# A change to a kernel

A Trainium2 kernel in raw Bass. Each change is traced through the code before it is run; then its result is given, and at the end why.

## The inputs

From the reference program:

~~~python
kernel_name = 'mk_adaln_d2_jaxref_r8_ab4df4'
~~~

The reference program's inputs, by name, type and shape:

~~~text
L0_attn_x: float32 [4, 1024, 128]
L0_attn_Wi: float32 [512, 128]
L0_attn_conv_w: float32 [256, 1, 4]
L0_attn_conv_b: float32 [256]
L0_attn_Wx: float32 [96, 256]
L0_attn_Wdt: float32 [256, 64]
L0_attn_bdt: float32 [256]
L0_attn_A_log: float32 [256, 16]
L0_attn_Dp: float32 [256]
L0_attn_Wo: float32 [128, 256]
L0_ffn_router_w: float32 [8, 128]
L0_ffn_w_gate: float32 [8, 256, 128]
L0_ffn_w_up: float32 [8, 256, 128]
L0_ffn_w_down: float32 [8, 128, 256]
L0_c: float32 [4, 128]
L0_wmod: float32 [128, 768]
L1_attn_W_in: float32 [128, 772]
L1_attn_conv_w: float32 [512, 4]
L1_attn_conv_b: float32 [512]
L1_attn_dt_bias: float32 [4]
L1_attn_A_log: float32 [4]
L1_attn_D: float32 [4]
L1_attn_rms_w: float32 [256]
L1_attn_W_out: float32 [256, 128]
L1_attn_ln_g: float32 [128]
L1_attn_ln_b: float32 [128]
L1_ffn_gate_w: float32 [8, 128]
L1_ffn_gate_b: float32 [8]
L1_ffn_expert_bias: float32 [8]
L1_ffn_w1: float32 [8, 128, 512]
L1_ffn_b1: float32 [8, 512]
L1_ffn_w2: float32 [8, 512, 128]
L1_ffn_b2: float32 [8, 128]
L1_c: float32 [4, 128]
L1_wmod: float32 [128, 768]
~~~

## The kernel

This version passes the check below. Parts that the changes do not touch are left out, as marked.

~~~python
from contextlib import ExitStack
import concourse.bass as bass
from concourse import mybir
ALU = mybir.AluOpType
ACT = mybir.ActivationFunctionType
F32 = mybir.dt.float32
BF16 = mybir.dt.bfloat16
F16 = mybir.dt.float16
AX = mybir.AxisListType.X
P = 128
NBATCH = 4
SEQ = 1024
# ... lines 13 to 15 left out
COL = 512
NCOL = SEQ // COL
TAPS = 4
PAD = TAPS - 1
# ... lines 20 to 22 left out
HALVES = D_IN // P
N0 = 16
RANK = 64
# ... lines 26 to 38 left out
               "fetched3 fetched4 fetched5 fetched6 fetched7 stored0 stored1")
ROUTE_SEMS = "step chosen_done counted marked taken split spot_step"
def mamba(nc, a, m):
    UNITS = 2 * N0
    TOTAL = NBATCH * UNITS
    BS, CS, BUS, HS, DS, XS = 4, 5, 5, 6, 5, 3
    LEAD = 3
    on_pool = lambda g: g % UNITS % 3 == 2
    vector_products = [0]
    pool_products = [0]
    for g in range(TOTAL):
        vector_products.append(vector_products[-1] + (0 if on_pool(g) else 2))
        pool_products.append(pool_products[-1] + (1 if on_pool(g) else 0))
    Z, XP = (5, 6, 8, 11), (4, 7, 10, 13)
    Z_SILU, X_SILU, LOW, V, SOFT, SUM, U = 12, 14, 16, 18, 23, 25, 27
    GATE, OUT, COUNT = (18, 1), (22, 2), (24, 5)
    MOMENTS, ROOT, SHIFT, HAT, TURN, BACK, LOGITS = 14, 15, 16, 25, (27, 29), (28, 30), 31
    CHAIN = 8
    halves = [(j, c) for c in range(NCOL) for j in range(HALVES)]
    half_of = lambda g: g % UNITS // N0
    kept_by_pool = lambda g: half_of(g) == 0 and on_pool(g)
    kept_by_act = lambda g: half_of(g) == 0 and not on_pool(g)
    act_kept, pool_kept = [0], [0]
# ... lines 62 to 68 stand in the diff
    ROWS, STORE_ROWS, LOAD_ROWS, WEIGH_OUT, FIRST_MOD, LAYER1 = 3, 11, 13, 17, 9, 4
    BLOCKS = 12
    CLEARED, FIRST_MOMENTS = 1, 2 + BT + 6
    SCALED = FIRST_MOMENTS + 2
    TAPPED = SCALED + TAPS
    DIAGONAL = TAPPED + HALVES
    OTHER_MOMENTS = DIAGONAL + TILES - BT + 6
    SHIFTED = OTHER_MOMENTS + 1
    MODULATED = SHIFTED + 7
    SILU_C, FIRST_ROOT, DECAY0, OTHER_ROOT, DECAY1 = 1, 3, 4, 6, 7
    def pieces(b, s):
        out = []
        if b == 0:
            if s == FIRST_MOD:
                out += [("columns", 0, 0)]
            if s == FIRST_LOW:
# ... lines 85 to 90 stand in the diff
        if s in Z:
            out += [("z", b, Z.index(s))]
        if b + 1 < NBATCH:
            if s in XP:
                out += [("x", b + 1, XP.index(s))]
            if LOW <= s < LOW + 2:
# ... lines 97 to 102 stand in the diff
            out += [("back", b - 1, BACK.index(s))]
        return out
    early_keys = [("turn", 0, 0), ("x", 0, 0), ("x", 0, 1), ("turn", 0, 1), ("low", 0, 0), ("v", 0, 0), ("v", 0, 1),
                  ("turn", 1, 0), ("turn", 1, 1), ("x", 0, 2), ("x", 0, 3), ("mod", 0, 0), ("mod", 0, 1), ("mod", 0, 2)]
    place, placed = {}, {}
    for key in early_keys:
        place[key] = len(place)
    for b in range(NBATCH):
        for s in range(UNITS):
            placed[b, s] = len(place)
            for key in pieces(b, s):
                place[key] = len(place)
    read = lambda *key: place[key] + 1
    with ExitStack() as ctx:
        sb = lambda name, shape, dt=F32: ctx.enter_context(nc.sbuf_tensor("ma_" + name, shape, dt))
        sem = lambda name: m.kept.enter_context(nc.semaphore("ma_" + name))
        y_ps = ctx.enter_context(nc.psum_tensor("y_ps", [P, HALVES, COL], F32))
        decay = [ctx.enter_context(nc.psum_tensor(f"decay_ps{i}", [P, COL], F32)) for i in range(DS)]
        piece = ctx.enter_context(nc.psum_tensor("piece_ps", [P, COL], F32))
        x_at = [sb(f"xp{i}", [P, HALVES, COL]) for i in range(XS)]
        xp = lambda b, c: x_at[(NCOL * b + c) % XS]
        sz = sb("sz", [P, HALVES, SEQ])
        delta = [sb(f"delta{r}", [P, HALVES, SEQ]) for r in range(2)]
        u = [sb(f"u{r}", [P, HALVES, SEQ]) for r in range(2)]
        low = sb("low", [RANK + 2 * N0, SEQ])
        row_b = [sb(f"row_b{i}", [P, COL]) for i in range(BS)]
        row_c = [sb(f"row_c{i}", [P, COL]) for i in range(CS)]
        bu = [sb(f"bu{i}", [P, HALVES, COL]) for i in range(BUS)]
        h = [sb(f"h{i}", [P, HALVES, COL]) for i in range(HS)]
        carry = sb("carry", [P, HALVES, N0])
        cT, scT = sb("cT", [P, 2, NBATCH]), sb("scT", [P, 2, NBATCH])
        dp0, rms = sb("dp0", [P, HALVES]), sb("rms", [P, HALVES])
        wo = sb("wo", [P, NBATCH, HALVES, P])
        hat = sb("hat", [P, BT, P])
        mean, var, shift = (sb(n, [P, BT]) for n in ("mean", "var", "shift"))
        rows = [nc.dram_tensor(f"bc_rows{b}", (2 * N0, SEQ), F32).ap() for b in range(NBATCH)]
        first_x, mod_loaded, taps_loaded, x_loaded, rest_loaded = (
# ... lines 140 to 150 stand in the diff
        loaded_b = [sem(f"loaded_b{i}") for i in range(BS)]
        loaded_c = [sem(f"loaded_c{i}") for i in range(CS)]
        block = ctx.enter_context(nc.Block())
        col = lambda c: slice(c * COL, (c + 1) * COL)
        both = lambda row: row[:].unsqueeze(1).broadcast_to([P, HALVES, COL])
        flat = lambda t: t[:].rearrange("p j t -> p (j t)")
        cw0, cw1 = (flat(delta[1])[:, i * TAPS * D_IN:(i + 1) * TAPS * D_IN].rearrange("p (k d) -> p k d", k=TAPS)
                    for i in range(2))
        wmod = [flat(u[1])[:, l * 6 * P:(l + 1) * 6 * P] for l in range(2)]
        win0, wout_raw = (flat(u[1])[:, 12 * P + i * D_IN:12 * P + (i + 1) * D_IN] for i in range(2))
        wout_raw = wout_raw.rearrange("p (j n) -> p j n", j=HALVES)
        modulation = m.gate[0:NBATCH].rearrange("b l g n d -> b (l g n) d")[:, 0:BLOCKS + 2, :]
        by_layer = modulation[:, 0:BLOCKS, :].rearrange("b (l j) d -> b l j d", l=2)
        ln_rows = m.lng_gate[0:NBATCH, 0:2, :]
        size = m.lnb_gate[0:NBATCH].rearrange("b (l g) d -> b l g d", l=2)
        xn = [h[0], h[HS - 1]]
        xn = [t[:].rearrange("p j (t d) -> p (j t) d", d=P) for t in xn]
        mean0, rstd0, tmp0, shift0 = m.weight[:, 0, :], m.weight[:, 1, :], m.mx[0][:, 0, :], m.mx[0][:, 1, :]
        first_banks = {("turn", 0, 0): (y_ps[:, 0, :], None), ("x", 0, 0): (decay[0][:], None),
                       ("x", 0, 1): (decay[1][:], None), ("turn", 0, 1): (decay[2][:], None),
                       ("low", 0, 0): (decay[3][:], None), ("v", 0, 0): (decay[4][:], None),
                       ("v", 0, 1): (piece[:], None), ("turn", 1, 0): (y_ps[:, 0, :], ("turn", 0, 0)),
                       ("turn", 1, 1): (y_ps[:, 1, :], None), ("x", 0, 2): (piece[:], ("v", 0, 1)),
                       ("x", 0, 3): (y_ps[:, 0, :], ("turn", 1, 0)), ("mod", 0, 0): (y_ps[:, 1, :], ("turn", 1, 1)),
                       ("mod", 0, 1): (piece[:], ("x", 0, 2)), ("mod", 0, 2): (y_ps[:, 0, :], ("x", 0, 3))}
        last_use = [("x", 0, 0), ("x", 0, 1), ("turn", 0, 1), ("low", 0, 0), ("v", 0, 0)]
        bank_of = lambda key: first_banks[key][0] if key in first_banks else piece[:]
        def delta_ready(engine, b, c):
# ... lines 179 to 185 stand in the diff
                sp.wait_ge(piece_read, read("low", b, NCOL - 1))
                sp.dma_start(rows[b], low[RANK:RANK + 2 * N0, :]).then_inc(stored, 16)
            def store_half(c):
                sp.wait_ge(piece_read, read("low", 0, c))
                sp.dma_start(rows[0][:, col(c)], low[RANK:RANK + 2 * N0, col(c)]).then_inc(stored, 16)
            def load_b(g):
                b, c, n = g // UNITS, half_of(g), g % N0
                if g < UNITS and n == 0:
                    sp.wait_ge(stored, 16 * (c + 1))
                elif g % UNITS == 0:
                    sp.wait_ge(stored, 16 * (b + 2))
                if g >= BS:
                    sp.wait_ge(bu_done, g - BS + 1)
                sp.dma_start(row_b[g % BS][:], rows[b][2 * n, col(c)].partition_broadcast(P)).then_inc(loaded_b[g % BS], 16)
            def load_c(g):
                b, c, n = g // UNITS, half_of(g), g % N0
                if g >= CS:
                    before = g - CS
                    sp.wait_ge(product_done, vector_products[before + 1])
                    if pool_products[before + 1]:
                        sp.wait_ge(pool_product_done, pool_products[before + 1])
                sp.dma_start(row_c[g % CS][:], rows[b][2 * n + 1, col(c)].partition_broadcast(P)
                             ).then_inc(loaded_c[g % CS], 16)
            def store_rows(b):
                sp.wait_ge(piece_read, read("back", b, 1))
# ... lines 211 to 228 left out
            load(m.ident[:], a["ident"], mod_loaded)
# ... lines 230 to 272 left out
            for g in range(TOTAL):
                b, s = g // UNITS, g % UNITS
                if g == FIRST_LOW + 4:
# ... lines 276 to 298 left out
        def _(pe):
            def project(bank, weights, b, c, taps):
                for k in taps:
                    mm = pe.matmul(bank, weights(k), m.hT[:, b, c * COL + k:c * COL + k + COL],
                                   start=(k == taps[0]), stop=(k == taps[-1]))
                return mm
            def wait_x(b, c):
                if b + c == 0:
                    pe.wait_ge(piece_read, read("x", 0, 1))
                else:
                    pe.wait_ge(silu_done, 2 * b + c)
            def columns(bank, l):
                for g in range(2):
                    for j in range(2):
                        mm = pe.matmul(bank[:, (2 * g + j) * NBATCH:(2 * g + j + 1) * NBATCH],
                                       wmod[l][:, (3 * g + j) * P:(3 * g + j + 1) * P], scT[:, l, :], start=True, stop=True)
                return mm
            def make(key, bank):
                kind, b, i = key
                if kind == "turn":
# ... lines 319 to 323 left out
                    for t in range(BT // 2):
                        mm = pe.transpose(bank[:, t * P:(t + 1) * P], source[:, i * (BT // 2) + t, :], m.ident[:])
                elif kind == "hat":
                    pe.wait_ge(hat_done, BT * (b + 2) + (i + 1) * (BT // 2))
                    for t in range(BT // 2):
                        mm = pe.transpose(bank[:, t * P:(t + 1) * P], hat[:, i * (BT // 2) + t, :], m.ident[:])
                elif kind == "back":
                    for t in range(i * (BT // 2), (i + 1) * (BT // 2)):
                        mm = pe.transpose(bank[:, t % (BT // 2) * P:(t % (BT // 2) + 1) * P],
                                          m.hT[:, b, PAD + t * P:PAD + (t + 1) * P], m.ident[:])
                elif kind == "x":
                    j, c = halves[i]
                    pe.wait_ge(piece_read, read("turn", b, c))
                    mm = project(bank, lambda k: m.wc0[:, k, j * P:(j + 1) * P], b, c, range(TAPS))
                elif kind == "z":
                    j, c = halves[i]
                    mm = project(bank, lambda k: m.wz0[:, j * P:(j + 1) * P], b, c, [PAD])
                elif kind == "low":
                    wait_x(b, i)
                    for j in range(HALVES):
                        mm = pe.matmul(bank[0:RANK + 2 * N0, :], m.wx[:, j, :], xp(b, i)[:, j, :], start=(j == 0),
                                       stop=(j == 1))
                elif kind == "v":
# ... lines 347 to 352 stand in the diff
                    for l in range(2):
                        mm = pe.matmul(bank[0:NBATCH, l * 2 * P:(l + 1) * 2 * P], scT[:, l, :], wmod[l][:, COL:6 * P],
                                       start=True, stop=True)
                else:
                    l = i // 2
                    mm = pe.matmul(bank[0:NBATCH, :], scT[:, l, :], wmod[l][:, 0:COL], start=True, stop=True)
                mm.then_inc(piece_done, 1)
            def skip(b, c):
                if b + c > 0:
                    pe.wait_ge(yg_done, 2 * b + c)
                else:
                    pe.wait_ge(piece_read, read("mod", 0, 2))
                    pe.wait_ge(prep, DIAGONAL)
                wait_x(b, c)
                for j in range(HALVES):
                    pe.matmul(y_ps[:, j, :], m.diagD0[:, j, :], xp(b, c)[:, j, :], start=True, stop=True)
            def add_state(g):
                if g % N0 == 0:
                    skip(g // UNITS, half_of(g))
                for j in range(HALVES):
                    if on_pool(g):
                        pe.wait_ge(pool_product_done, pool_products[g + 1])
                    else:
                        pe.wait_ge(product_done, vector_products[g] + j + 1)
                    mm = pe.matmul(y_ps[:, j, :], m.ident[:], h[g % HS][:, j, :], start=False, stop=True,
                                   skip_group_check=True)
                mm.then_inc(acc_done, 1)
            def project_out(b, c):
# ... lines 381 to 383 left out
                if c == 0:
                    pe.wait_ge(piece_read, placed[b, OUT[0]])
                elif b == 0:
                    pe.wait_ge(piece_read, placed[1, OUT[1]])
# ... lines 388 to 395 left out
            def logits(b):
                pe.wait_ge(piece_read, read("back", b, 1))
# ... lines 398 to 405 left out
            pe.wait_ge(mod_loaded, 48)
            columns(y_ps[:, 1, :], 0).then_inc(mod_done, 1)
            for key in early_keys:
                bank, before = first_banks[key]
                if before is not None:
                    pe.wait_ge(piece_read, read(*before))
                if key == ("x", 0, 0):
                    pe.wait_ge(prep, CLEARED)
                    pe.wait_ge(prep, TAPPED)
                if key == ("turn", 1, 1):
                    pe.wait_ge(prep, SCALED)
                if key == ("low", 0, 0):
                    pe.wait_ge(taps_loaded, 16 * 8)
                if key == ("mod", 0, 0):
                    pe.wait_ge(rest_loaded, 16 * 13)
                make(key, bank)
            for b in range(NBATCH):
                for s in range(UNITS):
                    if s == OUT[0]:
                        project_out(b, 0)
                    if b > 0 and s == OUT[1]:
                        project_out(b - 1, 1)
                    for key in pieces(b, s):
                        pe.wait_ge(piece_read, place[key])
                        if b > 0 and s == (XP[0] if b + 1 < NBATCH else Z[0]):
                            pe.wait_ge(x_done, 2 * (b - 1) + 2)
                        if s in (FIRST_TURN[3], TURN[0]):
                            pe.wait_ge(x_done, 2 * b + 1)
                        make(key, piece[:])
                    if b > 0 and s == LOGITS:
                        logits(b - 1)
                    if b * UNITS + s >= 2:
                        add_state(b * UNITS + s - 2)
            add_state(TOTAL - 2)
            add_state(TOTAL - 1)
            project_out(NBATCH - 1, 1)
        @block.scalar
        def _(act):
            def soften(b, c):
                r = b % 2
                act.wait_ge(piece_read, read("v", b, 2 * c + 1))
                act.activation(u[r][:, :, col(c)], u[r][:, :, col(c)], ACT.Exp, scale=-1.0).then_inc(soft_step, 1)
            def soften_log(b, c):
                r = b % 2
                act.wait_ge(soft_step, 2 * b + c + 1)
                act.activation(u[r][:, :, col(c)], u[r][:, :, col(c)], ACT.Ln, bias=1.0).then_inc(ln_done, 1)
            def read_piece(key):
                kind, b, i = key
                bank = bank_of(key)
                act.wait_ge(piece_done, place[key] + 1)
                if kind in ("turn", "hat"):
                    sub = int(kind == "hat")
                    ins = act.activation(m.hT[:, b, PAD + i * COL:PAD + (i + 1) * COL], bank, ACT.Identity,
                                         bias=m.shift[:, 0, sub, b:b + 1], scale=m.scale[:, 0, sub, b:b + 1])
                elif kind == "back":
                    ins = act.activation(hat[:, i * (BT // 2):(i + 1) * (BT // 2), :],
                                         bank.rearrange("p (t d) -> p t d", t=BT // 2), ACT.Copy)
                elif kind == "x":
                    j, c = halves[i]
                    if 2 * b + c >= XS:
                        act.wait_ge(u_done, 2 * b + c - XS + 1)
                    ins = act.activation(xp(b, c)[:, j, :], bank, ACT.Identity if b + c > 0 else ACT.Silu,
                                         bias=m.cb0[:, j:j + 1])
                elif kind == "z":
                    j, c = halves[i]
                    ins = act.activation(sz[:, j, col(c)], bank, ACT.Copy)
                elif kind == "low":
                    if b > 0:
                        act.wait_ge(stored, 16 * (b + 1))
                    ins = act.activation(low[:, col(i)], bank[0:RANK + 2 * N0, :], ACT.Copy)
                elif kind == "v":
                    j, c = halves[i]
                    r = b % 2
                    if b == 1:
                        act.wait_ge(pool_prep, 10)
                    if b > 1:
# ... lines 482 to 487 stand in the diff
                    ins = act.activation(m.scale[:, 1], columns[:, :, 1, :], ACT.Identity, bias=1.0)
                elif i == 1:
                    two = bank[0:NBATCH, :].rearrange("b (l n d) -> b l n d", l=2, n=2)
                    act.activation(modulation[:, 4:6, :], two[:, 0], ACT.Copy)
                    ins = act.activation(modulation[:, 10:12, :], two[:, 1], ACT.Copy)
                else:
                    l = i // 2
                    ins = act.activation(modulation[:, 6 * l:6 * l + 4, :],
                                         bank[0:NBATCH, :].rearrange("b (n d) -> b n d", n=4), ACT.Copy)
                ins.then_inc(piece_read, 1)
            def state_decay(g, j):
                b, c, n = g // UNITS, half_of(g), g % N0
                s = 2 * g + j
                if n == 0 and j == 0:
                    delta_ready(act, b, c)
                if s == 0:
                    act.wait_ge(pool_prep, 1)
                if s < DS:
                    act.wait_ge(piece_read, read(*last_use[s]))
                else:
                    before, side = (s - DS) // 2, (s - DS) % 2
                    if on_pool(before):
# ... lines 510 to 512 left out
                    if kept_by_act(before):
                        act.activation(carry[:, side, before % N0:before % N0 + 1], decay[s % DS][:, COL - 1:COL], ACT.Copy
                                       ).then_inc(act_carry, 1)
                        act.wait_ge(act_carry, act_kept[before] + side + 1)
                act.activation(decay[s % DS][:], delta[b % 2][:, j, col(c)], ACT.Exp, scale=m.negA0[:, j, n:n + 1]
# ... lines 518 to 523 left out
            def make_hat(b, t):
                if t == 0:
# ... lines 526 to 528 left out
                    else:
                        act.wait_ge(piece_done, read("turn", 3, 1))
                act.activation(hat[:, t, :], m.X[:, b * BT + t, :], ACT.Identity, bias=shift[:, t:t + 1],
                               scale=var[:, t:t + 1]).then_inc(hat_done, 1)
            def make_first_hat(b, t):
                if t == 0:
                    act.wait_ge(prep, SHIFTED)
                    if b == 3:
                        act.wait_ge(piece_done, read("turn", 2, 1))
# ... lines 538 to 572 left out
            act.wait_ge(piece_read, read("x", 0, 3))
            xs = xp(0, 1)
            act.activation(xs[:], xs[:], ACT.Silu).then_inc(silu_done, 1)
            act.preload_act_table_set("natural_log_exp_and_others")
            for b in range(NBATCH):
                more = b + 1 < NBATCH
                for s in range(UNITS):
# ... lines 580 to 596 left out
                    if more and s == X_SILU:
                        act.wait_ge(piece_read, read("x", b + 1, 3))
                        for c in range(NCOL):
                            xs = xp(b + 1, c)
                            act.activation(xs[:], xs[:], ACT.Silu).then_inc(silu_done, 1)
                        act.preload_act_table_set("natural_log_exp_and_others")
                    if s == Z_SILU:
                        act.wait_ge(piece_read, read("z", b, 3))
                        for c in range(NCOL):
                            z = sz[:, :, col(c)]
                            act.activation(z, z, ACT.Silu).then_inc(z_silu_done, 1)
                        act.preload_act_table_set("natural_log_exp_and_others")
                    if b == 0 and s == ROWS:
                        act.wait_ge(rest_loaded, 16 * 13)
                        act.activation(m.negA1[:], m.negA1[:], ACT.Exp).then_inc(act_prep, 1)
                    if b == 0 and s == FIRST_SOFT:
                        soften(0, 1)
                    if b == 0 and s == FIRST_SOFT + 1:
                        soften_log(0, 1)
                    if more and s == SOFT:
                        for c in range(NCOL):
                            soften(b + 1, c)
                    if more and SOFT < s <= SOFT + 2:
# ... lines 620 to 629 stand in the diff
                pool.tensor_tensor(u[r][:, :, col(c)], delta[r][:, :, col(c)], xp(b, c)[:], ALU.mult).then_inc(u_done, 1)
            def make_bu(g):
                b, c = g // UNITS, half_of(g)
                pool.wait_ge(loaded_b[g % BS], 16 * (g // BS + 1))
                pool.wait_ge(u_done, 2 * b + c + 1)
                if g >= BUS:
                    pool.wait_ge(scan_done, 2 * (g - BUS) + 2)
                pool.tensor_tensor(bu[g % BUS][:], u[b % 2][:, :, col(c)], both(row_b[g % BS]), ALU.mult).then_inc(bu_done, 1)
            def times_c(g):
                n = g % N0
                pool.wait_ge(loaded_c[g % CS], 16 * (g // CS + 1))
                pool.wait_ge(scan_done, 2 * g + 2)
                hs = h[g % HS]
                if kept_by_pool(g):
                    pool.tensor_copy(carry[:, :, n:n + 1], hs[:, :, COL - 1:COL]).then_inc(pool_carry, 1)
                    pool.wait_ge(pool_carry, pool_kept[g + 1])
                pool.tensor_tensor(hs[:], hs[:], both(row_c[g % CS]), ALU.mult).then_inc(pool_product_done, 1)
            def moments(b):
                tiles = slice(b * BT, (b + 1) * BT)
                even, odd = m.stats[:, tiles, 1], m.stats[:, tiles, 4]
                pool.wait_ge(counted, BT * (b + 1))
                if b > 0:
                    pool.wait_ge(hat_done, BT * (b + 2))
# ... lines 653 to 665 left out
                pool.wait_ge(rstd_done, b + 1)
                pool.tensor_tensor(shift[:], mean[:], var[:], ALU.mult).then_inc(shift_done, 1)
            def prepare_layer1(i):
                if i == 0:
                    pool.wait_ge(rest_loaded, 16 * 13)
                if i < TAPS:
                    pool.tensor_tensor(m.wc1[:, i, :], m.win1[:, 0:D_IN], cw1[:, i, :], ALU.mult).then_inc(pool_prep, 1)
                elif i < TAPS + HALVES:
                    j = i - TAPS
                    pool.tensor_scalar(m.wout1[:, j, :], wout_raw[:, j, :], rms[:, j:j + 1], None, ALU.mult
                                       ).then_inc(pool_prep, 1)
                else:
                    pool.tensor_scalar(m.count128[:], m.count[:, 0:TILES], float(P), None, ALU.mult).then_inc(pool_prep, 1)
                    pool.tensor_tensor(m.gb1[:, 0, :], m.gb1[:, 0, :], m.gb1[:, 1, :], ALU.add).then_inc(pool_prep, 1)
                    pool.wait_ge(act_prep, DECAY1)
                    pool.tensor_scalar(m.negA1[:], m.negA1[:], -1.0, None, ALU.mult).then_inc(pool_prep, 1)
            def weigh_out(b):
                pool.wait_ge(rows_moved, 16 * 2)
                pool.tensor_tensor(wo[:, b], m.wo0[:], m.gate[:, 0, 0, b, :].unsqueeze(1).broadcast_to([P, HALVES, P]),
                                  ALU.mult).then_inc(wo_done, 1)
            pool.wait_ge(act_prep, DECAY0)
            pool.tensor_scalar(m.negA0[:], m.negA0[:], -1.0, None, ALU.mult).then_inc(pool_prep, 1)
            for g in range(LEAD):
# ... lines 689 to 702 stand in the diff
                    weigh_out(s - WEIGH_OUT)
                if g + LEAD < TOTAL:
                    make_bu(g + LEAD)
                if g > 0 and on_pool(g - 1):
                    times_c(g - 1)
                if b > 0:
                    if s == MOMENTS:
                        moments(b - 1)
                    if s == SHIFT:
                        make_shift(b - 1)
            if on_pool(TOTAL - 1):
                times_c(TOTAL - 1)
        @block.vector
        def _(dve):
            def scan(g, j):
                n = g % N0
                s = 2 * g + j
                dve.wait_ge(bu_done, g + 1)
                dve.wait_ge(decay_done, s + 1)
                d = decay[s % DS]
                if on_pool(g) and g >= HS:
                    dve.wait_ge(acc_done, g - HS + 1)
                past = 0.0
# ... lines 726 to 734 left out
            def times_c(g, j):
# ... lines 736 to 739 left out
                elif g in (0, HS - 1):
                    dve.wait_ge(piece_done, read("turn", min(g, 1), 1))
                dve.wait_ge(loaded_c[g % CS], 16 * (g // CS + 1))
                dve.tensor_tensor(h[g % HS][:, j, :], decay[s % DS][:], row_c[g % CS][:], ALU.mult).then_inc(product_done, 1)
            def gate(b, c):
                dve.wait_ge(acc_done, b * UNITS + (c + 1) * N0)
                dve.wait_ge(z_silu_done, 2 * b + c + 1)
                z = sz[:, :, col(c)]
                dve.tensor_tensor(z, y_ps[:], z, ALU.mult).then_inc(yg_done, 1)
            def make_first_delta():
                d = delta[0][:, :, col(0)]
                dve.wait_ge(ln_done, 1)
                dve.tensor_tensor(d, d, u[0][:, :, col(0)], ALU.add).then_inc(first_delta, 1)
# ... lines 753 to 763 left out
            def then_prep(ins):
                preps[0] += 1
                ins.then_inc(prep, 1)
# ... lines 767 to 786 left out
            def modulate_rows(i):
                gates = by_layer[:, :, 2:6:3, :]
                settle()
                if i == 0:
                    dve.wait_ge(piece_read, read("mod", 0, 2))
                    scales = by_layer[:, :, 1:6:3, :]
                    then_prep(dve.tensor_scalar(scales, scales, 1.0, None, ALU.add))
                elif i == 1:
                    then_prep(dve.tensor_scalar(size, gates, -1.0, 0.25, ALU.mult, ALU.max))
                elif i == 2:
                    then_prep(dve.scalar_tensor_tensor(size, gates, 1.0, size, ALU.mult, ALU.max))
                elif i == 3:
                    then_prep(dve.tensor_scalar(gates, gates, 0.0, 2.0, ALU.is_ge, ALU.mult))
                elif i == 4:
# ... lines 801 to 823 left out
            for j in range(HALVES):
                then_prep(dve.tensor_scalar(m.diagD0[:, j, :], m.ident[:], dp0[:, j:j + 1], None, ALU.mult))
# ... lines 826 to 832 left out
            dve.wait_ge(first_delta, 1)
            dve.tensor_tensor(u[0][:, :, col(0)], delta[0][:, :, col(0)], xp(0, 0)[:], ALU.mult).then_inc(u_done, 1)
# ... lines 835 to 863 left out
def route(nc, a, m, layer):
# ... lines 865 to 872 left out
    own_marks = lambda g: sum(2 if q in by_act else 3 for q in range(g))
    with ExitStack() as ctx:
        sb = lambda name, shape, dt=F32: ctx.enter_context(nc.sbuf_tensor(tag + name, shape, dt))
        sem = lambda name: m.kept.enter_context(nc.semaphore(tag + name))
# ... lines 877 to 902 left out
        if layer == 0:
# ... lines 904 to 908 left out
            moment_step, root_step, hat_done, act_hat_done, turned, written, lg_done, back_done, back_read = (
                sem(n) for n in "moment_step root_step hat_done act_hat_done turned written lg_done back_done "
# ... lines 911 to 913 left out
        def _(pe):
            if layer == 0:
                for r in range(2):
                    pe.wait_ge(hat_done if r else act_hat_done, HALF)
                    for t in range(HALF):
                        tr = pe.transpose(hat_ps[r][:, t * P:(t + 1) * P], hat[:, r * HALF + t, :], m.ident[:])
# ... lines 920 to 926 left out
                for r in range(2):
                    for t in range(r * HALF, (r + 1) * HALF):
                        tr = pe.transpose(hat_ps[r][:, t % HALF * P:(t % HALF + 1) * P],
                                          m.hT[:, LAST, PAD + t * P:PAD + (t + 1) * P], m.ident[:])
# ... lines 931 to 946 left out
        def _(act):
            if layer == 0:
# ... lines 949 to 960 left out
                for r in range(2):
                    act.wait_ge(back_done, r + 1)
                    act.activation(hat[:, r * HALF:(r + 1) * HALF, :], hat_ps[r][:].rearrange("p (t d) -> p t d", t=HALF),
                                   ACT.Copy).then_inc(back_read, 1)
# ... lines 965 to 974 left out
        def _(dve):
            steps = m.route_steps
            def step_of(ins):
                steps[0] += 1
                ins.then_inc(step, 1)
            def settle():
                dve.wait_ge(step, steps[0])
            def then(ins):
                step_of(ins)
# ... lines 984 to 1088 left out
def sorted_experts(nc, m, layer):
# ... lines 1090 to 1093 left out
    GROUP, READ = 4, 8
    ROWS, AHEAD, WS, HS = 8, 4, 7, 3
    tag = f"s{layer}_"
    with ExitStack() as ctx:
        sb = lambda name, shape, dt=F32: ctx.enter_context(nc.sbuf_tensor(tag + name, shape, dt))
        sem = lambda name: m.sems["so_" + name]
# ... lines 1100 to 1108 left out
        copied, turned, turn_read, up_done, act_done, ht_done, out_done, out_read = (
            sem(n) for n in "copied turned turn_read up_done act_done ht_done out_done out_read".split())
        fetched = [sem(f"fetched{i}") for i in range(ROWS)]
        stored = [sem(f"stored{i}") for i in range(2)]
# ... lines 1113 to 1122 left out
        def _(pe):
            def turn(s):
# ... lines 1125 to 1127 left out
                pe.transpose(xt_ps[s % 2][:, 0:P], rows[s % ROWS][:], m.ident[:]).then_inc(turned, 1)
# ... lines 1129 to 1153 left out
        def _(act):
            def read_turned(s):
# ... lines 1156 to 1158 left out
                act.activation(xt[s % 2][:], xt_ps[s % 2][:, 0:P], ACT.Copy).then_inc(turn_read, 1)
            def activate(s):
# ... lines 1161 to 1165 left out
                else:
                    if s >= HS:
                        act.wait_ge(out_done, base + s - HS + 1)
                    for f in range(FB):
                        ins = act.activation(ht[s % HS][:, f * P:(f + 1) * P], up_ps[s % 2][:, f * P:(f + 1) * P],
                                             ACT.Relu, bias=w[s % WS][:, 2 * F1 + f:2 * F1 + f + 1])
                    ins.then_inc(ht_done, 1)
# ... lines 1173 to 1178 left out
        def _(dve):
# ... lines 1180 to 1194 left out
            def read_out(s):
                g, t = s // GROUP, s % GROUP
                if t == 0 and g >= 2:
                    dve.wait_ge(stored[g % 2], 16 * (base // (2 * GROUP) + g // 2))
# ... lines 1199 to 1216 left out
        def _(sp):
            for g in range(slots // GROUP):
                sp.wait_ge(out_read, base + (g + 1) * GROUP)
                sp.dma_start(m.ys[layer][g * GROUP * P:(g + 1) * GROUP * P, :].rearrange("(q p) d -> p q d", p=P),
                             outs[g % 2][:]).then_inc(stored[g % 2], 16)
            for r in range(2):
                sp.wait_ge(stored[r], 16 * ((base + slots) // (2 * GROUP)))
def combine(nc, m):
    GROUP = 4
    GROUPS = TILES // GROUP
    BUFFERS = 4
    with ExitStack() as ctx:
        sb = lambda name, shape, dt=F32: ctx.enter_context(nc.sbuf_tensor("c1_" + name, shape, dt))
        sem = lambda name: m.kept.enter_context(nc.semaphore("c1_" + name))
        y = [sb(f"y{i}", [P, GROUP, P]) for i in range(BUFFERS)]
        fetched, before = m.rows_fetched, m.fetches
        x_done, stored = sem("x_done"), sem("stored")
# ... lines 1234 to 1253 left out
        def _(sp):
            for g in range(GROUPS):
                sp.wait_ge(x_done, 2 * g + 2)
                sp.dma_start(m.out[g // 2, g % 2 * COL:(g % 2 + 1) * COL, :].rearrange("(t p) d -> p t d", p=P),
                             m.X[:, g * GROUP:(g + 1) * GROUP, :]).then_inc(stored, 16)
            sp.wait_ge(stored, 16 * GROUPS)
def middle(nc, m):
    ROUNDS = range(NBATCH + 2)
    UPDATES = BT - 1
    GROUP, GROUPS, FETCH = 4, 2, 4
# ... lines 1264 to 1267 left out
    CS, AHEAD = 3, 4
    valid = lambda b: 0 <= b < NBATCH
    def pieces(b, s):
# ... lines 1271 to 1287 left out
        elif valid(n):
            if s < 4:
                out += [("x", n, s // 2, s % 2)]
            elif s < 6:
# ... lines 1292 to 1297 left out
    halves = [[("raw", 0, 2, c), ("raw", 0, 3, c), ("x", 0, 0, c), ("x", 0, 1, c)] for c in range(NCOL)]
# ... lines 1299 to 1301 left out
    for key in [("n10", 0, 0)] + halves[0] + [("n10", 0, 1)] + halves[1] + gates + rows_back:
# ... lines 1303 to 1307 left out
    read = lambda *key: place[key] + 1
# ... lines 1309 to 1313 left out
    with ExitStack() as ctx:
        sb = lambda name, shape, dt=F32: ctx.enter_context(nc.sbuf_tensor("mi_" + name, shape, dt))
        two = lambda name, shape: [sb(f"{name}{i}", shape) for i in range(2)]
        sem = lambda name: m.kept.enter_context(nc.semaphore("mi_" + name))
# ... lines 1318 to 1332 left out
        xdt, xdd, S = (two(n, [P, HEADS, HD]) for n in ("xdt", "xdd", "S"))
# ... lines 1334 to 1339 left out
        rows = [nc.dram_tensor(f"cs_rows{b}", (BT * HEADS, P), F32).ap() for b in range(NBATCH)]
# ... lines 1341 to 1348 left out
        names = ("piece_done piece_read silu_done conv_step combined small hats_done n10_var n10_rstd n10_xn "
# ... lines 1350 to 1354 left out
        (piece_done, piece_read, silu_done, conv_step, combined, small, hats_done, n10_var, n10_rstd, n10_xn,
# ... lines 1356 to 1359 left out
         x_done, below_done, ex_done) = (sem(n) for n in names)
        cs_loaded = [sem(f"cs_loaded{i}") for i in range(CS)]
        fetched = [sem(f"fetched{i}") for i in range(FETCH)]
        m.rows_fetched, m.fetches = fetched, 16 * 2 * GROUP * (TILES // GROUP // FETCH)
        block = ctx.enter_context(nc.Block())
        col = lambda c: slice(c * COL, (c + 1) * COL)
# ... lines 1366 to 1371 left out
        def wait(engine, semaphore, count):
            if count > 0:
                engine.wait_ge(semaphore, count)
        @block.sync
        def _(sp):
# ... lines 1377 to 1391 left out
            def store_normed(n):
                sp.wait_ge(piece_read, read("back11", n, 1))
# ... lines 1394 to 1410 left out
        def _(pool):
# ... lines 1412 to 1432 left out
            for n in range(3):
                for g in range(GROUPS):
                    if (n, g) == (1, 0):
                        pool.wait_ge(n10_xn, GROUP)
                    elif (n, g) == (1, 1):
                        pool.wait_ge(n10_xn, BT)
                    elif (n, g) == (2, 0):
                        pool.wait_ge(piece_read, read("raw", 0, 3, 1))
                    elif (n, g) == (2, 1):
# ... lines 1442 to 1460 left out
        def _(pe):
            def piece(key):
                i = place[key]
                bank = pre[i % 2]
                wait(pe, piece_read, i - 1)
                kind, n = key[:2]
                if kind in ("n10", "n11"):
                    r = key[2]
                    pe.wait_ge(n10_xn if kind == "n10" else n11_xn, BT * n + (r + 1) * GROUP)
                    for t in range(GROUP):
                        mm = pe.transpose(bank[:, t * P:(t + 1) * P], m.rows[:, n * BT + r * GROUP + t, :], m.ident[:])
                elif kind in ("back10", "back11"):
                    r = key[2]
                    pe.wait_ge(piece_read, read("n10" if kind == "back10" else "n11", n, r))
                    for t in range(r * GROUP, (r + 1) * GROUP):
                        mm = pe.transpose(bank[:, t % GROUP * P:(t % GROUP + 1) * P], m.hT[:, n, PAD + t * P:PAD + (t + 1) * P],
                                          m.ident[:])
                else:
                    j, c = key[2:]
                    pe.wait_ge(piece_read, read("n10", n, c))
                    taps = range(TAPS) if kind == "x" else [PAD]
                    for k in taps:
                        weights = (m.wc1[:, k, j * P:(j + 1) * P] if kind == "x" else
                                   m.win1[:, j * P:(j + 1) * P] if kind == "raw" else m.wz1[:, j * P:(j + 1) * P])
                        mm = pe.matmul(bank[:], weights, m.hT[:, n, c * COL + k:c * COL + k + COL],
                                       start=(k == taps[0]), stop=(k == taps[-1]))
                mm.then_inc(piece_done, 1)
            def time_steps(n):
                pe.wait_ge(piece_read, read("n10", n, 1))
# ... lines 1490 to 1500 left out
            def logits(n):
                pe.wait_ge(piece_read, read("n11", n, 1))
# ... lines 1503 to 1506 left out
            def overlap(T):
                b = T // BT
                pe.wait_ge(silu_done, SILU * b + 2)
                pe.matmul(g_ps, xbc[b % 2][2][:, tok(T)], xbc[b % 2][3][:, tok(T)], start=True, stop=True
                          ).then_inc(g_done, 1)
            def turn(T):
                b, t = divmod(T, BT)
                pe.wait_ge(silu_done, SILU * b + 4)
# ... lines 1515 to 1517 left out
                for j in range(3 if t < UPDATES else 2):
                    tr = pe.transpose(tr_ps[:, j * P:(j + 1) * P], xbc[b % 2][j][:, tok(T)], m.ident[:])
# ... lines 1520 to 1567 left out
            for key in halves[0]:
# ... lines 1569 to 1571 left out
            for key in halves[1][:3]:
# ... lines 1573 to 1575 left out
            for key in halves[1][3:] + gates:
# ... lines 1577 to 1607 left out
        def _(act):
            def read_piece(key):
                i = place[key]
                bank = pre[i % 2]
                kind, n = key[:2]
                act.wait_ge(piece_done, i + 1)
                if kind in ("n10", "n11"):
                    sub, r = int(kind == "n11"), key[2]
                    ins = act.activation(m.hT[:, n, PAD + r * COL:PAD + (r + 1) * COL], bank[:], ACT.Identity,
                                         bias=m.shift[:, 1, sub, n:n + 1], scale=m.scale[:, 1, sub, n:n + 1])
                elif kind in ("back10", "back11"):
                    first = n * BT + key[2] * GROUP
                    ins = act.activation(m.rows[:, first:first + GROUP, :], bank[:].rearrange("p (t d) -> p t d", t=GROUP),
                                         ACT.Copy)
                else:
                    j, c = key[2:]
                    if kind == "raw":
                        wait(act, conv_step, convolved(n))
                    dst = (raw[j - 2][:, PAD + c * COL:PAD + (c + 1) * COL] if kind == "raw" else
                           xbc[n % 2][j][:, col(c)] if kind == "x" else sz[n % 2][:, j, col(c)])
                    ins = act.activation(dst, bank[:], ACT.Copy)
                ins.then_inc(piece_read, 1)
# ... lines 1630 to 1643 left out
            def exps(n):
                act.wait_ge(sums_done, n + 1)
                wait(act, row_stored, 16 * n)
                act.activation(row_sb[:], row_ps, ACT.Copy).then_inc(row_read, 1)
# ... lines 1648 to 1650 left out
            def enter(n):
                act.wait_ge(piece_read, read("x", n, 1, 1))
                act.wait_ge(conv_step, convolved(n) + 2 * TAPS)
                for j in (2, 3, 0, 1):
                    xs = xbc[n % 2][j]
                    act.activation(xs[:], xs[:], ACT.Silu, bias=m.cb1[:, j:j + 1]).then_inc(silu_done, 1)
            def gate(n):
                act.wait_ge(piece_read, read("z", n, 1, 1))
                for j in range(HALVES):
                    z = sz[n % 2][:, j, :]
                    act.activation(z, z, ACT.Silu).then_inc(silu_done, 1)
# ... lines 1662 to 1666 left out
            def spans(T):
# ... lines 1668 to 1671 left out
                for h in range(HEADS):
                    ins = act.activation(dec[T % AHEAD][:, h, :], cs[T % CS][:, h, :], ACT.Relu, scale=-1.0,
                                         bias=cum[b % 2][:, t, h:h + 1])
                ins.then_inc(rel_done, 1)
# ... lines 1676 to 1687 left out
            def apply(n):
                act.wait_ge(ln_shift, n + 1)
                o = outs[n % 2]
                for t in range(BT):
                    ins = act.activation(o[:, t, :], o[:, t, :], ACT.Identity, bias=shifted[:, t:t + 1],
                                         scale=rstd["ln"][:, t:t + 1])
                ins.then_inc(ln_applied, 1)
# ... lines 1695 to 1703 left out
            for key in halves[0]:
# ... lines 1705 to 1707 left out
            for key in halves[1][:2]:
                read_piece(key)
            soften(0)
            read_piece(halves[1][2])
            exps(0)
            for c in range(NCOL):
                if c == 1:
                    read_piece(halves[1][3])
                    for key in gates:
                        read_piece(key)
                act.wait_ge(piece_read, read("x", 0, 1, c))
                act.wait_ge(conv_step, (c + 1) * 2 * TAPS)
                for j in (2, 3, 0, 1):
                    xs = xbc[0][j][:, col(c)]
                    silu = act.activation(xs, xs, ACT.Silu, bias=m.cb1[:, j:j + 1])
                    if c == 1:
                        silu.then_inc(silu_done, 1)
# ... lines 1725 to 1762 left out
        def _(dve):
            steps = [0]
            def step(ins):
                steps[0] += 1
                ins.then_inc(small, 1)
# ... lines 1768 to 1807 left out
            def convolve(n, k):
                for q, j in enumerate(CONV):
                    src, dst, tap = raw[q][:, k:k + SEQ], xbc[n % 2][j], m.tap1[:, j, k:k + 1]
                    if k == 0:
                        dve.wait_ge(piece_read, read("raw", n, j, 1))
# ... lines 1813 to 1816 left out
            def convolve_half(c, k):
                for q, j in enumerate(CONV):
                    src, dst = raw[q][:, c * COL + k:c * COL + k + COL], xbc[0][j][:, col(c)]
                    tap = m.tap1[:, j, k:k + 1]
                    if k == 0:
                        dve.wait_ge(piece_read, read("raw", 0, j, c))
# ... lines 1823 to 1864 left out
            def new_state(T):
# ... lines 1866 to 1872 left out
                else:
                    dve.wait_ge(s_done, updates(T))
                    for h in range(HEADS):
                        ins = dve.scalar_tensor_tensor(new[:, h, :], old[:, h, :], elast[b % 2][:, t, h:h + 1],
                                                       added_ps[:, h, :], ALU.mult, ALU.add)
                    ins.then_inc(s_done, 1)
            def gate(T):
# ... lines 1880 to 1885 left out
                dve.wait_ge(silu_done, SILU * b + 6)
# ... lines 1887 to 1894 left out
            def scale_out(G):
# ... lines 1896 to 1898 left out
                dve.wait_ge(piece_read, read("back10", b, 1))
# ... lines 1900 to 2019 left out
def build(nc, a, out):
    with ExitStack() as ctx:
# ... lines 2022 to 2026 left out
        m.ident = sb("ident", [P, P])
# ... lines 2028 to 2083 left out
        for name in SORTED_SEMS.split():
            m.sems["so_" + name] = ctx.enter_context(nc.semaphore("so_" + name))
        for name in ROUTE_SEMS.split():
            m.sems["ro_" + name] = ctx.enter_context(nc.semaphore("ro_" + name))
# ... lines 2088 to 2102 left out
def kernel(**inputs):
# ... lines 2104 to 2140 left out
    arrays["ident"] = np.eye(P, dtype=np.float32)
# ... lines 2142 to 2149 left out
    for name, v in arrays.items():
        aps[name] = nc.dram_tensor("in_" + name, v.shape, mybir.dt.from_np(v.dtype), kind="ExternalInput").ap()
    out = nc.dram_tensor("out", (NBATCH, SEQ, P), F32, kind="ExternalOutput").ap()
# ... lines 2153 to 2155 left out
~~~

## The check

Each version is built for the chip and then run in the instruction-level simulator with its race detector on. The run must end, and the outputs must be finite and agree with the reference within bounds. A version can fail by a data race, a semaphore race, a deadlock, NaN or inf, wrong values, a read of memory that it has not written, or a refusal by the build. The simulator fills memory that was never written with NaN and refuses most reads of bytes that still belong to an earlier tile.

## Change 1, to the kernel above

~~~diff
--- before.py
+++ after.py
@@ -62,7 +62,7 @@
     for g in range(TOTAL):
         act_kept.append(act_kept[-1] + (2 if kept_by_act(g) else 0))
         pool_kept.append(pool_kept[-1] + (1 if kept_by_pool(g) else 0))
-    FIRST_LOW, FIRST_V, FIRST_SOFT, FIRST_SUM, FIRST_U = 1, 2, 5, 7, 8
+    FIRST_LOW, FIRST_V, FIRST_SOFT, FIRST_SUM, FIRST_U = 1, 2, 5, 7, 9
     WARM = 14
     FIRST_HAT = {2: 9, 3: 17}
     FIRST_TURN = {2: 14, 3: 24}
@@ -85,6 +85,8 @@
                 out += [("low", 0, 1)]
             if FIRST_V <= s < FIRST_V + HALVES:
                 out += [("v", 0, HALVES + s - FIRST_V)]
+            if s == FIRST_SUM:
+                out += [("sum", 0, HALVES), ("sum", 0, HALVES + 1)]
             for n in FIRST_TURN:
                 if FIRST_TURN[n] <= s < FIRST_TURN[n] + 2:
                     out += [("turn", n, s - FIRST_TURN[n])]
@@ -97,6 +99,8 @@
                 out += [("low", b + 1, s - LOW)]
             if V <= s < V + 4:
                 out += [("v", b + 1, s - V)]
+            if SUM <= s < SUM + 2:
+                out += [("sum", b + 1, 2 * (s - SUM)), ("sum", b + 1, 2 * (s - SUM) + 1)]
         if b > 0 and s in TURN:
             out += [("hat", b - 1, TURN.index(s))]
         if b > 0 and s in BACK:
@@ -140,11 +144,11 @@
             sem(n) for n in "first_x mod_loaded taps_loaded x_loaded rest_loaded".split())
         mod_done, prep, act_prep, pool_prep, xn_done, rows_moved = (
             sem(n) for n in "mod_done prep act_prep pool_prep xn_done rows_moved".split())
-        (piece_done, piece_read, silu_done, z_silu_done, soft_step, ln_done, first_delta, delta_done, u_done, stored, bu_done,
+        (piece_done, piece_read, silu_done, z_silu_done, soft_step, ln_done, first_delta, u_done, stored, bu_done,
          decay_done, scan_done, product_done, pool_product_done, acc_done, yg_done, out_done, x_done, wo_done,
          counted, chain, var_log, rstd_done, shift_done, hat_done, logits_done, logits_read, act_carry,
          pool_carry) = (
-            sem(n) for n in ("piece_done piece_read silu_done z_silu_done soft_step ln_done first_delta delta_done u_done stored "
+            sem(n) for n in ("piece_done piece_read silu_done z_silu_done soft_step ln_done first_delta u_done stored "
                              "bu_done decay_done scan_done product_done pool_product_done acc_done yg_done out_done "
                              "x_done wo_done counted chain var_log rstd_done shift_done hat_done logits_done "
                              "logits_read act_carry pool_carry").split())
@@ -179,7 +183,7 @@
             if b + c == 0:
                 engine.wait_ge(first_delta, 1)
             else:
-                engine.wait_ge(delta_done, 2 * b + c)
+                engine.wait_ge(piece_read, read("sum", b, 2 * c + 1))
         @block.sync
         def _(sp):
             def store(b):
@@ -347,6 +351,11 @@
                     j, c = halves[i]
                     pe.wait_ge(piece_read, read("low", b, c))
                     mm = pe.matmul(bank, m.wdt0[:, j * P:(j + 1) * P], low[0:RANK, col(c)], start=True, stop=True)
+                elif kind == "sum":
+                    j, c = halves[i]
+                    pe.wait_ge(ln_done, 2 * b + c + 1)
+                    pe.matmul(bank, m.ident[:], delta[b % 2][:, j, col(c)], start=True, stop=False)
+                    mm = pe.matmul(bank, m.ident[:], u[b % 2][:, j, col(c)], start=False, stop=True)
                 elif kind == "columns":
                     mm = columns(bank, 1)
                 elif i == 1:
@@ -482,6 +491,9 @@
                         act.wait_ge(bu_done, (b - 1) * UNITS)
                     act.activation(delta[r][:, j, col(c)], bank, ACT.Relu, bias=m.bdt0[:, j:j + 1])
                     ins = act.activation(u[r][:, j, col(c)], bank, ACT.Abs, bias=m.bdt0[:, j:j + 1])
+                elif kind == "sum":
+                    j, c = halves[i]
+                    ins = act.activation(delta[b % 2][:, j, col(c)], bank, ACT.Copy)
                 elif kind == "columns":
                     columns = bank[:, 0:4 * NBATCH].rearrange("p (g j b) -> p g j b", g=2, j=2)
                     act.activation(m.shift[:, 1], columns[:, :, 0, :], ACT.Copy)
@@ -620,10 +632,6 @@
                         soften_log(b + 1, s - SOFT - 1)
         @block.gpsimd
         def _(pool):
-            def make_delta(b, c):
-                d = delta[b % 2][:, :, col(c)]
-                pool.wait_ge(ln_done, 2 * b + c + 1)
-                pool.tensor_tensor(d, d, u[b % 2][:, :, col(c)], ALU.add).then_inc(delta_done, 1)
             def make_u(b, c):
                 r = b % 2
                 delta_ready(pool, b, c)
@@ -689,14 +697,10 @@
                 make_bu(g)
             for g in range(TOTAL):
                 b, s = g // UNITS, g % UNITS
-                if g == FIRST_SUM:
-                    make_delta(0, 1)
                 if g == FIRST_U:
                     make_u(0, 1)
                 if b == 0 and LAYER1 <= s < LAYER1 + TAPS + HALVES + 1:
                     prepare_layer1(s - LAYER1)
-                if b + 1 < NBATCH and SUM <= s < SUM + 2:
-                    make_delta(b + 1, s - SUM)
                 if b + 1 < NBATCH and U <= s < U + 2:
                     make_u(b + 1, s - U)
                 if b == 0 and WEIGH_OUT <= s < WEIGH_OUT + NBATCH:
~~~

### Trace

1. The diff, in order.
   - `FIRST_U` goes from 8 to 9.
   - `pieces` gains ("sum", 0, 2) and ("sum", 0, 3) at s = 7.
   - `pieces` gains four ("sum", b+1, i) keys at s = 25 and 26. All sums use the one `piece` bank.
   - Semaphore `delta_done` is removed from both name lists.
   - `delta_ready` now waits on `piece_read, read("sum", b, 2 * c + 1)`.
   - PE `make` gains "sum": two matmuls into the bank, reading `m.ident`, `delta` and `u`.
   - ACT `read_piece` gains "sum": a Copy from the bank into `delta`.
   - Pool loses `make_delta` and both of its calls.

2. Names and counts. The left and right name lists both lose `delta_done` at the same position, so unpacking still pairs up. `halves` is [(0,0), (1,0), (0,1), (1,1)], so i = 0, 1 belong to c = 0 and i = 2, 3 to c = 1. `read("sum", b, 2c+1)` therefore names the second half of column c. For b = 0, c = 1 it is key ("sum", 0, 3), which equals `HALVES + 1` and exists. b = 0, c = 0 keeps `first_delta`. `place` is filled from `pieces`, so later `read` and `placed` values shift consistently. These points close.

3. Operand legality. `pe.matmul(bank, m.ident[:], delta..., start=True, stop=False)` followed by `start=False, stop=True` writes 128 × 512 fp32, one 2 KiB bank. The identity is symmetric, so the result is delta + u. The first matmul clears the bank's bits and the second accumulates. The ACT read of PSUM and its fp32 write to SBUF are legal by the Trainium skill's PSUM page. Closed.

4. Are the operands ready? PE waits `ln_done >= 2b + c + 1`. For b + 1 = 1, `soften_log` runs in the ACT loop at s = 24 (c = 0) and s = 25 (c = 1). The sums stand at s = 25 and 26, each one unit later. For batch 0, `soften_log(0, 1)` is at s = 6 and the sum at s = 7, waiting for 2. `soften_log` waits for `soft_step`, and `soften` waits for the read of "v", so the Relu and Abs writes precede it. Closed.

5. Does the Copy into `delta` overwrite something still being read? PE reads that slice first, and ACT waits `piece_done >= place + 1`. The next sum waits `piece_read, place[key]`. `make_u` on Pool overwrites `u` only after `delta_ready`, that is, after ACT has read the sum that consumed it. Its removed `ln_done` wait also covered `xp`. That is still ordered: `silu_done`, then PE "low", "v" and "sum", then `piece_read`. For b ≥ 2, "v" waits `bu_done`, which comes after the old batch's `u_done`. Closed.

6. Could Pool block the chain? At s = 27, `make_u` needs ACT to have read the sums that PE makes at s = 25. `make_bu` has by then been issued up to unit 29. ACT's `state_decay` at g = 25 reuses banks of units near 22, and PE's `add_state` at s = 24 needs unit 22. None of these needs bu beyond 29. For the first batch, `make_u(0, 1)` at g = 9 needs s = 7, and bu 16 is made at step 13. No cycle appears.

7. The neighbours of the new PE pieces. The loop has `if s == OUT[0]: project_out(b, 0)` with OUT[0] = 22, then pieces. Which bank does `project_out` write? PSUM has eight banks: `y_ps` takes two, `decay` five, `piece` one. At s = 22, `y_ps` accumulates the second half (units 16 to 31), and the five `decay` banks rotate between ACT and DVE or Pool. `project_out(b, 0)` first waits `piece_read, placed[b, OUT[0]]`, meaning every earlier piece has been read. Its output therefore goes to `piece`; its own matmul lines are left out.

8. What protects that output until it is consumed? The wait printed is `if s in (FIRST_TURN[3], TURN[0]): pe.wait_ge(x_done, 2 * b + 1)`, that is, s = 24 or 27, and it stands inside `for key in pieces(b, s)`, so it is issued only where a piece exists. In the old order, the first piece after s = 22 was:
   - batch 0: ("turn", 3, 0) at s = 24, guarded by x_done ≥ 1;
   - batches 1 to 3: ("hat", b-1, 0) at s = 27, guarded by 2b + 1.

   "v" ends at s = 21, and "low", "x" and "z" end earlier.

9. The same with the new pieces. Batch 0: s = 24 still comes first and waits, so the sums at 25 and 26 are covered. Batch 1: at s = 24 `pieces(1, 24)` is empty, because `FIRST_TURN` is under b == 0. At s = 25 the list is ("sum", 2, 0), ("sum", 2, 1). Neither 25 nor 26 is in (24, 27), so no `x_done` wait is issued. Batch 2 is the same with ("sum", 3, ·). Batch 3 has no sums and waits at s = 27.

10. Does another wait order the consumer's read before the sum? Before the s = 25 sum, PE has `piece_read >= place[key]`, which counts only ACT's piece reads; `project_out` does not bump `place`. It also has `ln_done >= 2·2 + 1`, which ACT issues at its s = 24 after `soft_step`; ACT's printed waits there do not mention `x_done`. The `add_state` at s = 24 waits for unit 22's product on DVE (22 % 3 = 1). That would order the read only if DVE issued it before `times_c(22, 1)`. The DVE loop is left out, but `COUNT = (24, 5)` beside `OUT = (22, 2)` suggests that the output is taken about step 24, after unit 22.

11. The effect. In batches 1 and 2 the start=True matmul may overwrite the projection in `piece` while its consumer reads or has yet to read it. By the Trainium skill's PSUM page, TensorE writing one bank and quadrant while VectorE accesses it is a collision. With nothing ordering the pair, the detector reports it.

12. The guard at s = 4 for `project_out(b-1, 1)` at s = 2 is intact: in batches b > 0 no new piece falls at s = 2 or 3, and the `FIRST_SUM` pieces are in batch 0 only.

13. Weighing: operands, semaphores, slots and progress all hold. The one open place is `piece` between s = 22 and s = 27 in batches 1 and 2, where the new sums run ahead of the `x_done` wait. An unseen DVE order could still close it, but the printed lines do not. The forecast is an unordered access to the PSUM bank.

Verdict before the run: it fails with a data race (chance of passing: 14 in 100).

### Result

The version failed with a data race.

~~~text
PsumBankConflict: PSUM bank conflict (core 0): PE WRITE(piece_ps) and the earlier DVE READ(piece_ps) both use PSUM bank 7, partitions 0-31, and nothing orders them: the earlier instruction is DVE instruction #282 and engine PE is only synchronized with DVE instructions through #280.
Prior Instruction I-4487 : DVE TensorTensor wait:S[ma_out_done]>=3 out=[dt.float32@X_set+1024:[[4096, 128], [1, 512]]] in=[dt.float32@X_set+1024:[[4096, 128], [1, 512]], dt.float32@piece_ps_set:[[512, 128], [1, 512]]] op=AluOpType.add  update:S[ma_x_done]++1
Current Instruction I-1269 :  PE Matmult wait:S[ma_ln_done]>=5 out=[dt.float32@piece_ps_set:[[512, 128], [1, 512]]] in=[dt.float32@ma_delta0_set:[[2048, 128], [1, 512]], dt.float32@ident_set:[[128, 128], [1, 128]]] start_tensor_calc=True stop_tensor_calc=False tile_size=(128, 128) tile_position=(0, 0) 
~~~

## Trying a fix

Steps 9 and 10 found this. The PE write with `ma_ln_done>=5` is ("sum", 2, 0) at s = 25 of batch 1; DVE #282 is the `piece_ps` read raising `ma_x_done`, while PE is synchronized only through #280. The first sum needs the `x_done` wait, at `SUM`.

~~~diff
--- before.py
+++ after.py
@@ -439,5 +439,5 @@
                         if b > 0 and s == (XP[0] if b + 1 < NBATCH else Z[0]):
                             pe.wait_ge(x_done, 2 * (b - 1) + 2)
-                        if s in (FIRST_TURN[3], TURN[0]):
+                        if s in (FIRST_TURN[3], SUM, TURN[0]):
                             pe.wait_ge(x_done, 2 * b + 1)
                         make(key, piece[:])
~~~

At s = 25 of batches 1 and 2, PE now waits `x_done` at 3 and 5, the counts reached once the projection of column 0 is read. The later sums follow in PE order. The risk is a deadlock, if DVE reads the projection only after work that needs these sums. Batch 0 already makes the same wait at s = 24 and passes, so that risk is small; a second race hidden by the first remains possible. Chance of passing: 86 in 100.

The patched version passed the check.

The run confirms that the added wait orders the first sum at s = 25 of batches 1 and 2 after the DVE read, and that the feared deadlock does not occur; the DVE loop is left out, so the absence of a deadlock rests on the run alone. The patched version was not run on a chip. The patch cures the fault. It gives up the overlap of the sums at s = 25 with that read, which the shared bank forbids; the PE work behind them in program order waits too. In batch 0 the wait repeats the one at s = 24.

## Why change 1 failed

The rule that decides the case is the PSUM rule in step 11: by the Trainium skill's PSUM page, the chip does not arbitrate a TensorE write against a VectorE read in one bank and quadrant. Before the change, the first piece after s = 22 stood at 24 or 27, where the `x_done` wait was issued. A chip would likely be harmed when the timing overlaps, and also when the sum lands before the read, since its `start=True` matmul overwrites the projection (not run).

The trace in hindsight. The forecast was right. Steps 8 and 9 decided it.

Step 7's "rotate between ACT and DVE or Pool" is false: the Trainium skill's PSUM page bars GpSimd from PSUM, and Pool's `times_c` uses `h`, not `decay`.

Step 12's "The guard at s = 4" is false for batch 3, where `XP[0] if b + 1 < NBATCH else Z[0]` gives 5.

Step 7's bank for `project_out` rested on left-out lines, and step 10 guessed the DVE order from `COUNT`. The message settles both doubts: the read is from `piece_ps`, and PE was not synchronized with it.

To carry over. When new work is put on a shared PSUM bank in a schedule whose guard is keyed to particular steps, find the first user of the bank after each foreign write in every batch, and check that the guard is issued between that write and that user.
